# Moving the Mamba decay off TensorE and PSUM onto a DRAM round trip with broadcast loads, and re-dividing the PSUM banks and SBUF slots

A Trainium2 kernel in Tile, reviewed for correctness before it was run.

## The reference

~~~python
import numpy as np
import jax
import jax.numpy as jnp
def _softmax(x, axis=-1):
    return jax.nn.softmax(x, axis=axis)
def _gelu(x):
    return jax.nn.gelu(x, approximate=True)
def _silu(x):
    return jax.nn.silu(x)
def _sigmoid(x):
    return jax.nn.sigmoid(x)
def _layernorm(x, axis=-1, eps=1e-05):
    m = jnp.mean(x, axis=axis, keepdims=True)
    v = jnp.var(x, axis=axis, keepdims=True)
    return (x - m) / jnp.sqrt(v + eps)
def _scatter_add(tgt, idx, src, axis=0):
    return tgt.at[idx].add(src)
def _segment_sum(src, seg, n):
    return jax.ops.segment_sum(src, seg, n)
kernel_name = 'mk_hybrid_d1_jaxref_r4_f501b4'
def setup_inputs(seed: int=0):
    np.random.seed(seed)
    _w = jnp.asarray
    def _L0_attn_a_setup():
        import jax, jax.numpy as jnp
        import numpy as np
        D_MODEL = 256
        D_STATE = 16
        DT_RANK = 64
        DT_MIN = 0.001
        DT_MAX = 0.1
        key = jax.random.key(seed)
        ks = jax.random.split(key, 7)
        B, S = (2, 512)
        return {'x': jax.random.normal(ks[0], (B, S, D_MODEL), jnp.float32), 'w_in': jax.random.normal(ks[1], (D_MODEL, D_MODEL), jnp.float32) / np.sqrt(D_MODEL).astype(np.float32), 'w_x': jax.random.normal(ks[2], (D_MODEL, DT_RANK + 2 * D_STATE), jnp.float32) / np.sqrt(D_MODEL).astype(np.float32), 'w_dt': jax.random.normal(ks[3], (DT_RANK, D_MODEL), jnp.float32) / np.sqrt(DT_RANK).astype(np.float32), 'b_dt': jnp.zeros((D_MODEL,), jnp.float32), 'A_log': jax.random.normal(ks[5], (D_MODEL, D_STATE), jnp.float32) * 0.5, 'Dp': jax.random.normal(ks[6], (D_MODEL,), jnp.float32)}
    _L0_attn_a_in = _L0_attn_a_setup()
    def _L0_attn_b_setup():
        import jax, jax.numpy as jnp
        import numpy as np
        from jax import lax
        N_EMBD = 256
        N_HEAD = 16
        HEAD_DIM = N_EMBD // N_HEAD
        EPS = 1e-06
        B, T = (4, 512)
        def _feature_map(x):
            return jax.nn.elu(x) + 1.0
        key = jax.random.key(seed)
        ks = jax.random.split(key, 5)
        scale = 1.0 / np.sqrt(N_EMBD)
        return {'x': jax.random.normal(ks[0], (B, T, N_EMBD), jnp.float32), 'W_attn': jax.random.normal(ks[1], (N_EMBD, 3 * N_EMBD), jnp.float32) * scale, 'b_attn': jax.random.normal(ks[2], (3 * N_EMBD,), jnp.float32) * 0.01, 'W_proj': jax.random.normal(ks[3], (N_EMBD, N_EMBD), jnp.float32) * scale, 'b_proj': jax.random.normal(ks[4], (N_EMBD,), jnp.float32) * 0.01}
    _L0_attn_b_in = _L0_attn_b_setup()
    def _L0_ffn_setup():
        import jax, jax.numpy as jnp
        import numpy as np
        BLOCK = 16
        _GRID = jnp.array([0.0, 0.5, 1.0, 1.5, 2.0, 3.0, 4.0, 6.0], dtype=jnp.float32)
        _MID = jnp.array([0.25, 0.75, 1.25, 1.75, 2.5, 3.5, 5.0], dtype=jnp.float32)
        def fp4_quant_dequant(x):
            shape = x.shape
            xb = x.reshape(shape[:-1] + (shape[-1] // BLOCK, BLOCK))
            scale = jnp.max(jnp.abs(xb), axis=-1, keepdims=True) / 6.0
            scale = jnp.maximum(scale, jnp.float32(1e-12))
            xn = xb / scale
            idx = jnp.searchsorted(_MID, jnp.abs(xn))
            q = _GRID[idx] * jnp.sign(xn) * scale
            return q.reshape(shape)
        def fp4_linear(x, w):
            xq = fp4_quant_dequant(x)
            wq = fp4_quant_dequant(w)
            return jnp.einsum('bsk,nk->bsn', xq, wq)
        key = jax.random.key(seed)
        k1, k2, k3, k4 = jax.random.split(key, 4)
        H, I = (256, 704)
        x = jax.random.normal(k1, (4, 1024, H), dtype=jnp.float32)
        w_gate = jax.random.normal(k2, (I, H), dtype=jnp.float32) * 0.02
        w_up = jax.random.normal(k3, (I, H), dtype=jnp.float32) * 0.02
        w_down = jax.random.normal(k4, (H, I), dtype=jnp.float32) * 0.02
        return {'x': x, 'w_gate': w_gate, 'w_up': w_up, 'w_down': w_down}
    _L0_ffn_in = _L0_ffn_setup()
    _d = {'L0_attn_a_x': _L0_attn_a_in['x'], 'L0_attn_a_w_in': _L0_attn_a_in['w_in'], 'L0_attn_a_w_x': _L0_attn_a_in['w_x'], 'L0_attn_a_w_dt': _L0_attn_a_in['w_dt'], 'L0_attn_a_b_dt': _L0_attn_a_in['b_dt'], 'L0_attn_a_A_log': _L0_attn_a_in['A_log'], 'L0_attn_a_Dp': _L0_attn_a_in['Dp'], 'L0_attn_b_W_attn': _L0_attn_b_in['W_attn'], 'L0_attn_b_b_attn': _L0_attn_b_in['b_attn'], 'L0_attn_b_W_proj': _L0_attn_b_in['W_proj'], 'L0_attn_b_b_proj': _L0_attn_b_in['b_proj'], 'L0_ffn_w_gate': _L0_ffn_in['w_gate'], 'L0_ffn_w_up': _L0_ffn_in['w_up'], 'L0_ffn_w_down': _L0_ffn_in['w_down']}
    _x0 = _d['L0_attn_a_x']
    _d['L0_attn_a_x'] = jax.random.normal(jax.random.fold_in(jax.random.key(seed), 1), (16, 512, 256), dtype=_x0.dtype)
    del _x0
    return _d
def reference(L0_attn_a_x, L0_attn_a_w_in, L0_attn_a_w_x, L0_attn_a_w_dt, L0_attn_a_b_dt, L0_attn_a_A_log, L0_attn_a_Dp, L0_attn_b_W_attn, L0_attn_b_b_attn, L0_attn_b_W_proj, L0_attn_b_b_proj, L0_ffn_w_gate, L0_ffn_w_up, L0_ffn_w_down):
    def _L0_attn_a_ref(x, w_in, w_x, w_dt, b_dt, A_log, Dp):
        import jax, jax.numpy as jnp
        import numpy as np
        D_MODEL = 256
        D_STATE = 16
        DT_RANK = 64
        DT_MIN = 0.001
        DT_MAX = 0.1
        x_in = jnp.einsum('bsd,de->bse', x, w_in)
        proj = jnp.einsum('bsd,dp->bsp', x_in, w_x)
        dt_low, Bm, Cm = jnp.split(proj, [DT_RANK, DT_RANK + D_STATE], axis=-1)
        dt = jax.nn.softplus(jnp.einsum('bsr,rd->bsd', dt_low, w_dt) + b_dt) * (DT_MAX - DT_MIN) + DT_MIN
        A = -jnp.exp(A_log)
        b, s, d = x.shape
        h0 = jnp.zeros((b, d, D_STATE), x.dtype)
        dt_tm = jnp.swapaxes(dt, 0, 1)
        u_tm = jnp.swapaxes(x_in, 0, 1)
        B_tm = jnp.swapaxes(Bm, 0, 1)
        C_tm = jnp.swapaxes(Cm, 0, 1)
        def step(h, inp):
            dtt, ut, bt, ct = inp
            dA = dtt[:, :, None] * A
            barA = jnp.exp(dA)
            inp_term = jnp.einsum('bdn,bn,bd->bn', dA, bt, ut)
            h = barA * h + inp_term[:, None, :]
            y = jnp.einsum('bdn,bn->bd', h, ct) + Dp * ut
            return (h, y)
        _, ys = jax.lax.scan(step, h0, (dt_tm, u_tm, B_tm, C_tm))
        return jnp.swapaxes(ys, 0, 1)
    def _L0_attn_b_ref(x, W_attn, b_attn, W_proj, b_proj):
        import jax, jax.numpy as jnp
        import numpy as np
        from jax import lax
        N_EMBD = 256
        N_HEAD = 16
        HEAD_DIM = N_EMBD // N_HEAD
        EPS = 1e-06
        B, T = (4, 512)
        def _feature_map(x):
            return jax.nn.elu(x) + 1.0
        Bb, Tt, C = x.shape
        qkv = x @ W_attn + b_attn
        q, k, v = jnp.split(qkv, 3, axis=-1)
        def to_heads(t):
            return t.reshape(Bb, Tt, N_HEAD, HEAD_DIM).transpose(1, 0, 2, 3)
        q = _feature_map(to_heads(q))
        k = _feature_map(to_heads(k))
        v = to_heads(v)
        def step(carry, inp):
            kv, ksum = carry
            qt, kt, vt = inp
            kv = kv + kt[..., :, None] * vt[..., None, :]
            ksum = ksum + kt
            num = jnp.einsum('bhi,bhij->bhj', qt, kv)
            den = jnp.einsum('bhi,bhi->bh', qt, ksum)[..., None] + EPS
            return ((kv, ksum), num / den)
        init = (jnp.zeros((Bb, N_HEAD, HEAD_DIM, HEAD_DIM), x.dtype), jnp.zeros((Bb, N_HEAD, HEAD_DIM), x.dtype))
        _, y = lax.scan(step, init, (q, k, v))
        y = y.transpose(1, 0, 2, 3).reshape(Bb, Tt, C)
        return y @ W_proj + b_proj
    def _L0_ffn_ref(x, w_gate, w_up, w_down):
        import jax, jax.numpy as jnp
        import numpy as np
        BLOCK = 16
        _GRID = jnp.array([0.0, 0.5, 1.0, 1.5, 2.0, 3.0, 4.0, 6.0], dtype=jnp.float32)
        _MID = jnp.array([0.25, 0.75, 1.25, 1.75, 2.5, 3.5, 5.0], dtype=jnp.float32)
        def fp4_quant_dequant(x):
            shape = x.shape
            xb = x.reshape(shape[:-1] + (shape[-1] // BLOCK, BLOCK))
            scale = jnp.max(jnp.abs(xb), axis=-1, keepdims=True) / 6.0
            scale = jnp.maximum(scale, jnp.float32(1e-12))
            xn = xb / scale
            idx = jnp.searchsorted(_MID, jnp.abs(xn))
            q = _GRID[idx] * jnp.sign(xn) * scale
            return q.reshape(shape)
        def fp4_linear(x, w):
            xq = fp4_quant_dequant(x)
            wq = fp4_quant_dequant(w)
            return jnp.einsum('bsk,nk->bsn', xq, wq)
        gate = fp4_linear(x, w_gate)
        y = fp4_linear(x, w_up)
        h = jax.nn.silu(gate) * y
        return fp4_linear(h, w_down)
    x = L0_attn_a_x
    x = x + _L0_attn_a_ref(_layernorm(x, axis=-1), L0_attn_a_w_in, L0_attn_a_w_x, L0_attn_a_w_dt, L0_attn_a_b_dt, L0_attn_a_A_log, L0_attn_a_Dp)
    x = x + _L0_ffn_ref(_layernorm(x, axis=-1), L0_ffn_w_gate, L0_ffn_w_up, L0_ffn_w_down)
    x = x + _L0_attn_b_ref(_layernorm(x, axis=-1), L0_attn_b_W_attn, L0_attn_b_b_attn, L0_attn_b_W_proj, L0_attn_b_b_proj)
    x = x + _L0_ffn_ref(_layernorm(x, axis=-1), L0_ffn_w_gate, L0_ffn_w_up, L0_ffn_w_down)
    return x
_drawn_inputs = setup_inputs
def setup_inputs(seed=0):
    import zlib
    import numpy as np
    out = dict(_drawn_inputs(seed))
    spreads = {'L0_attn_a_b_dt': (0.0, 0.1)}
    factors = {'L0_attn_b_W_attn': 8.0,
     'L0_attn_b_b_attn': 8.0,
     'L0_attn_b_W_proj': 8.0,
     'L0_attn_b_b_proj': 8.0,
     'L0_ffn_w_gate': 8.0,
     'L0_ffn_w_up': 8.0,
     'L0_ffn_w_down': 8.0}
    for name, (base, spread) in spreads.items():
        noise = np.random.default_rng([zlib.crc32(name.encode()), seed]).standard_normal(out[name].shape)
        drawn = base * np.exp(spread * noise) if base else spread * noise
        out[name] = jnp.asarray(drawn.astype(out[name].dtype))
    for name, factor in factors.items():
        out[name] = (out[name] * factor).astype(out[name].dtype)
    return out
~~~

## The kernel before

This version passed the check below.

~~~python
import math
from contextlib import ExitStack
import concourse.bass as bass
import concourse.tile as tile
from concourse import mybir
from concourse.bass import ts
from concourse.masks import make_identity
from concourse._compat import with_exitstack
F32 = mybir.dt.float32
BF16 = mybir.dt.bfloat16
AF = mybir.ActivationFunctionType
ALU = mybir.AluOpType
AX = mybir.AxisListType
PSUM = bass.MemoryType.PSUM
P = 128
BLK = 16
STEP = 4194304.0
FLOOR = 8389632.0
TWELFTH = 0.08333334
@with_exitstack
def kernel_body(
    ctx: ExitStack,
    tc: tile.TileContext,
    x: bass.AP,
    w_in: bass.AP,
    w_x: bass.AP,
    w_dt: bass.AP,
    b_dt: bass.AP,
    a_log: bass.AP,
    d_skip: bass.AP,
    w_attn: bass.AP,
    b_attn: bass.AP,
    w_proj: bass.AP,
    b_proj: bass.AP,
    w_gate: bass.AP,
    w_up: bass.AP,
    w_down: bass.AP,
    out: bass.AP,
):
    nc = tc.nc
    B, S, D = x.shape
    NS = a_log.shape[1]
    R = w_dt.shape[0]
    FF = w_gate.shape[0]
    NH = 16
    HD = D // NH
    NC = S // P
    ND = D // P
    NR = (FF + P - 1) // P
    HF = FF // 2
    HB = P // HD
    G8 = P // NS
    NBAR = 2
    NV = 3
    DT_MIN, DT_MAX = 0.001, 0.1
    LN_EPS, DEN_EPS = 1e-5, 1e-6
    const = ctx.enter_context(tc.tile_pool(name="const", bufs=1))
    ps = ctx.enter_context(tc.tile_pool(name="ps", bufs=5, space=PSUM))
    ps_y = ctx.enter_context(tc.tile_pool(name="ps_y", bufs=1, space=PSUM))
    ps_a = ctx.enter_context(tc.tile_pool(name="ps_a", bufs=1, space=PSUM))
    state = {"bar": 0, "v": 0}
    def bank(name):
        return ps.tile([P, 512], F32, tag="bank", name=name)
    ident = const.tile([P, P], F32, name="ident")
    make_identity(nc, ident)
    ones = const.tile([P, P], F32, name="ones")
    nc.gpsimd.memset(ones, 1.0)
    neg_half = const.tile([P, NC], F32, name="neg_half")
    nc.gpsimd.memset(neg_half, -0.5)
    LN_C = math.exp(-DT_MIN / (DT_MAX - DT_MIN))
    half_c = const.tile([P, 1], F32, name="half_c")
    nc.gpsimd.memset(half_c, 0.5 * LN_C)
    causal = const.tile([P, P], F32, name="causal")
    nc.gpsimd.affine_select(
        out=causal, in_=ones, compare_op=ALU.is_ge, fill=0.0, base=0,
        pattern=[[1, P]], channel_multiplier=-1,
    )
    blocks = const.tile([P, HB, HD], F32, name="blocks")
    nc.gpsimd.memset(blocks, 1.0)
    nc.gpsimd.affine_select(
        out=blocks, in_=blocks, compare_op=ALU.is_ge, fill=0.0, base=0,
        pattern=[[-HD, HB], [0, HD]], channel_multiplier=1,
    )
    nc.gpsimd.affine_select(
        out=blocks, in_=blocks, compare_op=ALU.is_ge, fill=0.0, base=HD - 1,
        pattern=[[HD, HB], [0, HD]], channel_multiplier=-1,
    )
    fold32 = const.tile([P, 32], F32, name="fold32")
    nc.vector.tensor_reduce(
        fold32, ident.rearrange("p (q c) -> p c q", c=32), AX.X, ALU.add
    )
    fold8 = const.tile([P, G8], F32, name="fold8")
    nc.vector.tensor_reduce(
        fold8, ident.rearrange("p (q c) -> p c q", c=G8), AX.X, ALU.add
    )
    red = const.tile([P, 4, 32], F32, name="red")
    nc.gpsimd.memset(red, 0.0)
    for j in range(4):
        nc.vector.tensor_copy(red[:, j, j * G8 : (j + 1) * G8], fold8)
    w_in_sb = const.tile([P, ND, D], F32, name="w_in_sb")
    nc.sync.dma_start(w_in_sb, w_in.rearrange("(k p) e -> p k e", p=P))
    w_x_v = w_x.rearrange("(k p) e -> p k e", p=P)
    w_lo_sb = const.tile([P, ND, P], F32, name="w_lo_sb")
    nc.sync.dma_start(w_lo_sb[:, :, 0:R], w_x_v[:, :, 0:R])
    nc.sync.dma_start(w_lo_sb[:, :, R : 2 * R], w_x_v[:, :, 0:R])
    w_bc_sb = const.tile([P, ND, 2 * NS], F32, name="w_bc_sb")
    nc.sync.dma_start(w_bc_sb, w_x_v[:, :, R : R + 2 * NS])
    w_b_sb = const.tile([P, ND, NS, G8], F32, name="w_b_sb")
    w_c_sb = const.tile([P, ND, NS, G8], F32, name="w_c_sb")
    for k in range(ND):
        nc.gpsimd.tensor_copy(
            w_b_sb[:, k], w_bc_sb[:, k, 0:NS].unsqueeze(2).to_broadcast([P, NS, G8])
        )
        nc.gpsimd.tensor_copy(
            w_c_sb[:, k], w_bc_sb[:, k, NS : 2 * NS].unsqueeze(2).to_broadcast([P, NS, G8])
        )
    w_dt_sb = const.tile([P, P], F32, name="w_dt_sb")
    for e in range(ND):
        nc.sync.dma_start(w_dt_sb[e * R : (e + 1) * R], w_dt[:, ts(e, P)])
    b_dt_sb = const.tile([P, ND], F32, name="b_dt_sb")
    d_sb = const.tile([P, ND], F32, name="d_sb")
    b_qk_sb = const.tile([P, 2 * ND], F32, name="b_qk_sb")
    with nc.allow_non_contiguous_dma(reason="a few small vectors, once"):
        nc.scalar.dma_start(b_dt_sb, b_dt.rearrange("(k p) -> p k", p=P))
        nc.scalar.dma_start(d_sb, d_skip.rearrange("(k p) -> p k", p=P))
        nc.scalar.dma_start(b_qk_sb, b_attn[0 : 2 * D].rearrange("(k p) -> p k", p=P))
    b_row = const.tile([1, 2, D], F32, name="b_row")
    nc.scalar.dma_start(b_row[:, 0], b_attn[2 * D : 3 * D].unsqueeze(0))
    nc.scalar.dma_start(b_row[:, 1], b_proj.unsqueeze(0))
    vpads = [const.tile([P, NH // 2, 4, HD], F32, name=f"vpad{i}") for i in range(NV)]
    for t in vpads:
        nc.gpsimd.memset(t, 0.0)
    a_sb = const.tile([P, ND, NS], F32, name="a_sb")
    nc.sync.dma_start(a_sb, a_log.rearrange("(k p) n -> p k n", p=P))
    base = const.tile([P, ND, NS], F32, name="base")
    nc.gpsimd.memset(base, math.e)
    nc.gpsimd.tensor_tensor(a_sb, base, a_sb, ALU.pow)
    nc.vector.tensor_scalar(a_sb, a_sb, -1.0, None, ALU.mult)
    a_rep = const.tile([P, ND, NS, G8], F32, name="a_rep")
    for k in range(ND):
        nc.gpsimd.tensor_copy(
            a_rep[:, k], a_sb[:, k].unsqueeze(2).to_broadcast([P, NS, G8])
        )
    spread = const.tile([P, ND, 4, NS, G8], F32, name="spread")
    for e in range(ND):
        for j in range(4):
            nc.gpsimd.tensor_tensor(
                spread[:, e, j],
                a_sb[:, e].unsqueeze(2).to_broadcast([P, NS, G8]),
                fold32[:, j * G8 : (j + 1) * G8].unsqueeze(1).to_broadcast([P, NS, G8]),
                ALU.mult,
            )
    d_diag = const.tile([P, ND, P], F32, name="d_diag")
    b_relu = const.tile([P, ND], F32, name="b_relu")
    for e in range(ND):
        nc.vector.tensor_scalar(d_diag[:, e], ident, d_sb[:, e : e + 1], None, ALU.mult)
    nc.vector.tensor_scalar(b_relu, b_dt_sb, DT_MAX - DT_MIN, None, ALU.mult)
    bars = [const.tile([P, 2, S], F32, name=f"bar{i}") for i in range(NBAR)]
    for t in bars:
        nc.gpsimd.memset(t[:, :, 0:1], 0.0)
    w_qkv_sb = const.tile([P, ND, 3 * D], F32, name="w_qkv_sb")
    nc.scalar.dma_start(w_qkv_sb, w_attn.rearrange("(k p) e -> p k e", p=P))
    w_o_sb = const.tile([P, ND, D], F32, name="w_o_sb")
    nc.scalar.dma_start(w_o_sb, w_proj.rearrange("(k p) e -> p k e", p=P))
    def fp4(pool, src, n, name):
        nb = n // BLK
        amax = pool.tile([P, nb], F32, tag="q_amax", name=f"amax_{name}")
        nc.vector.tensor_reduce(
            amax, src.rearrange("p (b k) -> p b k", k=BLK), AX.X, ALU.max,
            apply_absolute_value=True,
        )
        half = pool.tile([P, nb], F32, tag="q_half", name=f"half_{name}")
        nc.vector.tensor_scalar(half, amax, -TWELFTH, -0.5e-12, ALU.mult, ALU.min)
        inv = pool.tile([P, nb], F32, tag="q_inv", name=f"inv_{name}")
        nc.vector.reciprocal(inv, half)
        def blk(t):
            return t.rearrange("p (b k) -> p b k", k=BLK)
        v = pool.tile([P, n], F32, tag="q_v", name=f"v_{name}")
        nc.vector.tensor_tensor(
            blk(v), blk(src), inv.unsqueeze(2).to_broadcast([P, nb, BLK]), ALU.mult
        )
        big = pool.tile([P, n], BF16, tag="q_big", name=f"big_{name}")
        nc.scalar.activation(big, v, AF.Abs, scale=STEP)
        nc.vector.scalar_tensor_tensor(v, big, FLOOR, v, ALU.max, ALU.subtract)
        nc.vector.scalar_tensor_tensor(v, big, FLOOR, v, ALU.max, ALU.subtract)
        nc.vector.tensor_tensor(
            blk(src), blk(v), half.unsqueeze(2).to_broadcast([P, nb, BLK]), ALU.mult
        )
    wgT = const.tile([P, ND, FF], F32, name="wgT")
    wuT = const.tile([P, ND, FF], F32, name="wuT")
    wdT = const.tile([P, NR, D], F32, name="wdT")
    NF = FF // P
    TAIL = FF - NF * P
    with tc.tile_pool(name="prep", bufs=2) as prep:
        for w, wT, nm in ((w_gate, wgT, "g"), (w_up, wuT, "u")):
            raw = prep.tile([P, NR, D], F32, tag="raw", name=f"raw_{nm}")
            nc.sync.dma_start(
                raw[:, 0:NF, :], w[0 : NF * P, :].rearrange("(r p) d -> p r d", p=P)
            )
            if TAIL:
                nc.gpsimd.memset(raw[:, NF, :], 0.0)
                nc.sync.dma_start(raw[0:TAIL, NF, :], w[NF * P :, :])
            fp4(prep, raw.rearrange("p r d -> p (r d)"), NR * D, f"w{nm}")
            for k in range(ND):
                for r0 in range(0, NR, 4):
                    r1 = min(r0 + 4, NR)
                    width = min(r1 * P, FF) - r0 * P
                    pt = bank(f"pt_{nm}_{k}_{r0}")
                    for r in range(r0, r1):
                        nc.tensor.transpose(
                            pt[:, ts(r - r0, P)], raw[:, r, ts(k, P)], ident
                        )
                    nc.scalar.copy(wT[:, k, r0 * P : r0 * P + width], pt[:, :width])
        raw_d = prep.tile([P, ND, FF], F32, tag="raw", name="raw_d")
        nc.sync.dma_start(raw_d, w_down.rearrange("(k p) f -> p k f", p=P))
        fp4(prep, raw_d.rearrange("p k f -> p (k f)"), ND * FF, "wd")
        for r in range(NR):
            rows = min(P, FF - r * P)
            pt = bank(f"pt_d_{r}")
            for k in range(ND):
                nc.tensor.transpose(
                    pt[:rows, ts(k, P)], raw_d[:, k, r * P : r * P + rows], ident
                )
            nc.scalar.copy(wdT[:rows, r, :], pt[:rows, :D])
    xp = ctx.enter_context(tc.tile_pool(name="xp", bufs=3))
    small = ctx.enter_context(tc.tile_pool(name="small", bufs=2))
    one = ctx.enter_context(tc.tile_pool(name="one", bufs=1))
    att = ctx.enter_context(tc.tile_pool(name="att", bufs=2))
    acts = [ctx.enter_context(tc.tile_pool(name=f"act{i}", bufs=1)) for i in range(2)]
    def layernorm(i, xt, name):
        stats = small.tile(
            [P, NC, nc.vector.BN_STATS_DIM], F32, tag=f"stats{i}", name=f"st_{name}"
        )
        mv = small.tile([P, NC, nc.vector.BN_AGGR_DIM], F32, tag=f"mv{i}", name=f"mv_{name}")
        for c in range(NC):
            nc.vector.bn_stats(stats[:, c, :], xt[:, c, :])
            nc.vector.bn_aggr(mv[:, c, :], stats[:, c, :])
        var = small.tile([P, NC], F32, tag=f"var{i}", name=f"var_{name}")
        nc.vector.tensor_scalar(var, mv[:, :, 1], LN_EPS, None, ALU.add)
        rstd = small.tile([P, NC], F32, tag=f"rstd{i}", name=f"rstd_{name}")
        nc.gpsimd.tensor_tensor(rstd, var, neg_half, ALU.pow)
        xn = acts[i].tile([P, NC, D], F32, tag="xn", name=f"xn_{name}")
        for c in range(NC):
            nc.vector.tensor_scalar(
                xn[:, c, :], xt[:, c, :], mv[:, c, 0:1], rstd[:, c : c + 1],
                ALU.subtract, ALU.mult,
            )
        return xn
    def to_features(i, t, name):
        tT = acts[i].tile([P, ND, S], F32, tag="tT", name=f"tT_{name}")
        for k in range(ND):
            pt = bank(f"pt_{name}_{k}")
            for c in range(NC):
                nc.tensor.transpose(pt[:, ts(c, P)], t[:, c, ts(k, P)], ident)
            nc.scalar.copy(tT[:, k, :], pt)
        return tT
    def mamba(b, xt):
        xn = layernorm(0, xt, f"m{b}")
        yield 4
        xnT = to_features(0, xn, f"m{b}")
        yield 1
        u = one.tile([P, ND, S], F32, tag="u", name=f"u_{b}")
        for e in range(ND):
            pu = bank(f"pu_{b}_{e}")
            for k in range(ND):
                nc.tensor.matmul(
                    pu, w_in_sb[:, k, ts(e, P)], xnT[:, k, :],
                    start=(k == 0), stop=(k == ND - 1),
                )
            nc.scalar.copy(u[:, e, :], pu)
        yield 1
        def from_u(w, name):
            p = bank(f"{name}_{b}")
            for k in range(ND):
                nc.tensor.matmul(
                    p, w[:, k], u[:, k, :], start=(k == 0), stop=(k == ND - 1)
                )
            return p
        low = one.tile([P, S], F32, tag="low", name=f"low_{b}")
        nc.scalar.copy(low, from_u(w_lo_sb, "plo"))
        soft = one.tile([P, ND, S], F32, tag="soft", name=f"soft_{b}")
        dt = one.tile([P, ND, S], F32, tag="dt", name=f"dt_{b}")
        pz = [bank(f"pz_{b}_{e}") for e in range(ND)]
        for e in range(ND):
            nc.tensor.matmul(
                pz[e], w_dt_sb[e * R : (e + 1) * R], low[e * R : (e + 1) * R],
                start=True, stop=True,
            )
        for e in range(ND):
            nc.scalar.activation(soft[:, e, :], pz[e], AF.Abs, bias=b_dt_sb[:, e : e + 1])
            nc.scalar.activation(
                dt[:, e, :], pz[e], AF.Relu, bias=b_relu[:, e : e + 1], scale=DT_MAX - DT_MIN
            )
        nc.scalar.activation(soft, soft, AF.Tanh, scale=0.5)
        nc.scalar.activation(soft, soft, AF.Ln, bias=half_c, scale=0.5 * LN_C)
        nc.vector.scalar_tensor_tensor(dt, soft, DT_MIN - DT_MAX, dt, ALU.mult, ALU.add)
        yield 2
        bm = one.tile([P, S], F32, tag="bm", name=f"bm_{b}")
        nc.scalar.copy(bm, from_u(w_b_sb.rearrange("p k n i -> p k (n i)"), "pbm"))
        cm = one.tile([P, S], F32, tag="cm", name=f"cm_{b}")
        nc.scalar.copy(cm, from_u(w_c_sb.rearrange("p k n i -> p k (n i)"), "pcm"))
        dtu = one.tile([P, ND, S], F32, tag="soft", name=f"dtu_{b}")
        nc.gpsimd.tensor_tensor(dtu, dt, u, ALU.mult)
        pg = bank(f"pg_{b}")
        for k in range(ND):
            nc.tensor.matmul(
                pg, a_rep[:, k].rearrange("p n i -> p (n i)"), dtu[:, k, :],
                start=(k == 0), stop=(k == ND - 1),
            )
        inp = one.tile([P, 2, S], F32, tag="inp", name=f"inp_{b}")
        nc.vector.tensor_tensor(
            inp, bm.unsqueeze(1).to_broadcast([P, 2, S]),
            pg.unsqueeze(1).to_broadcast([P, 2, S]), ALU.mult,
        )
        yield 2
        yT = one.tile([P, ND, S], F32, tag="soft", name=f"yT_{b}")
        def decay(e, j, q0):
            da = ps_a.tile([P, 2, S], F32, tag="da", name=f"da_{b}_{e}_{j}_{q0}")
            for i in range(2):
                rows = slice(32 * (q0 + i), 32 * (q0 + i) + 32)
                nc.tensor.matmul(
                    da[:, i, :], spread[rows, e, j].rearrange("p n i -> p (n i)"),
                    dt[rows, e, :], start=True, stop=True,
                )
            bar = bars[state["bar"] % NBAR]
            state["bar"] += 1
            nc.scalar.activation(bar[:, :, 1:S], da[:, :, 1:S], AF.Exp, scale=0.5)
            nc.scalar.activation(bar[:, :, 1:S], bar[:, :, 1:S], AF.Square)
            return bar
        steps = [(e, j, q0) for e in range(ND) for j in range(4) for q0 in (0, 2)]
        ahead = decay(*steps[0])
        for at, (e, j, q0) in enumerate(steps):
            bar = ahead
            if at + 1 < len(steps):
                ahead = decay(*steps[at + 1])
            if j == 0 and q0 == 0:
                py = ps_y.tile([P, S], F32, tag="y", name=f"py_{b}_{e}")
                nc.tensor.matmul(py, d_diag[:, e], u[:, e, :], start=True, stop=False)
            h = one.tile([P, 2, S], F32, tag="hs", name=f"h_{b}_{e}_{j}_{q0}", bufs=2)
            nc.vector.tensor_tensor_scan(
                h.rearrange("p i t -> p (i t)"), bar.rearrange("p i t -> p (i t)"),
                inp.rearrange("p i t -> p (i t)"), 0.0, ALU.mult, ALU.add,
            )
            nc.vector.tensor_tensor(h, h, cm.unsqueeze(1).to_broadcast([P, 2, S]), ALU.mult)
            for i in range(2):
                rows = slice(32 * (q0 + i), 32 * (q0 + i) + 32)
                nc.tensor.matmul(
                    py[rows, :], red[:, j, :], h[:, i, :], start=False, stop=(j == 3)
                )
            if j == 3 and q0 == 2:
                nc.scalar.copy(yT[:, e, :], py)
            yield 3.5
        for c in range(0, NC, 2):
            pt = bank(f"pt_y_{b}_{c}")
            for i in range(2):
                for e in range(ND):
                    nc.tensor.transpose(
                        pt[:, ts(i * ND + e, P)], yT[:, e, ts(c + i, P)], ident
                    )
            nc.vector.tensor_tensor(
                xt[:, c : c + 2, :], xt[:, c : c + 2, :],
                pt.rearrange("p (c d) -> p c d", d=D), ALU.add,
            )
        yield 1.5
    def ffn(i, nm, xt):
        act = acts[i]
        xq = layernorm(i, xt, nm)
        yield 4
        fp4(act, xq.rearrange("p c d -> p (c d)"), NC * D, nm)
        yield 7
        xqT = to_features(i, xq, nm)
        yield 1
        def hidden(c):
            h = act.tile([P, FF], F32, tag="h", name=f"h_{nm}_{c}", bufs=2)
            for f in range(2):
                cols = ts(f, HF)
                pg = bank(f"pg_{nm}_{c}_{f}")
                pu = bank(f"pu_{nm}_{c}_{f}")
                for pw, wT in ((pg, wgT), (pu, wuT)):
                    for k in range(ND):
                        nc.tensor.matmul(
                            pw[:, :HF], xqT[:, k, ts(c, P)], wT[:, k, cols],
                            start=(k == 0), stop=(k == ND - 1),
                        )
                sg = act.tile([P, HF], F32, tag="sg", name=f"sg_{nm}_{c}_{f}", bufs=2)
                nc.scalar.activation(sg, pg[:, :HF], AF.Tanh, scale=0.5)
                nc.vector.scalar_tensor_tensor(
                    sg, sg, 1.0, pg[:, :HF], ALU.add, ALU.mult
                )
                nc.vector.scalar_tensor_tensor(
                    h[:, cols], sg, 0.5, pu[:, :HF], ALU.mult, ALU.mult
                )
                yield 1
            fp4(act, h, FF, f"{nm}_{c}")
            hs.append(h)
            yield 5
        def down(c, h):
            hqT = act.tile([P, NR, P], F32, tag="hqT", name=f"hqT_{nm}_{c}", bufs=2)
            for r0 in range(0, NR, 4):
                r1 = min(r0 + 4, NR)
                pt = bank(f"pt_h_{nm}_{c}_{r0}")
                for r in range(r0, r1):
                    rows = min(P, FF - r * P)
                    nc.tensor.transpose(
                        pt[:rows, ts(r - r0, P)], h[:, r * P : r * P + rows], ident
                    )
                full = min(r1, NF)
                nc.scalar.copy(
                    hqT[:, r0:full, :],
                    pt[:, : (full - r0) * P].rearrange("p (r t) -> p r t", t=P),
                )
                if r1 > NF:
                    nc.scalar.copy(hqT[:TAIL, NF, :], pt[:TAIL, ts(NF - r0, P)])
            po = bank(f"po_{nm}_{c}")
            for r in range(NR):
                rows = min(P, FF - r * P)
                nc.tensor.matmul(
                    po[:, :D], hqT[:rows, r, :], wdT[:rows, r, :],
                    start=(r == 0), stop=(r == NR - 1),
                )
            nc.vector.tensor_tensor(xt[:, c, :], xt[:, c, :], po[:, :D], ALU.add)
        hs = []
        yield from hidden(0)
        for c in range(NC):
            if c + 1 < NC:
                yield from hidden(c + 1)
            down(c, hs[c])
            yield 0.5
    def place(h):
        return h % 4, 2 * (h % HB // 4) + h // HB
    def attention(b, xt):
        xn = layernorm(1, xt, f"a{b}")
        yield 4
        xnT = to_features(1, xn, f"a{b}")
        yield 1
        qk = []
        for side in range(2):
            ft = att.tile([P, ND, S], F32, tag=f"qk{side}", name=f"qk_{b}_{side}", bufs=1)
            for e in range(ND):
                je = side * ND + e
                pz = bank(f"pqk_{b}_{je}")
                for k in range(ND):
                    nc.tensor.matmul(
                        pz, w_qkv_sb[:, k, ts(je, P)], xnT[:, k, :],
                        start=(k == 0), stop=(k == ND - 1),
                    )
                bias = b_qk_sb[:, je : je + 1]
                ep = att.tile([P, ND, S], F32, tag="ep", name=f"ep_{b}_{je}", bufs=1)
                nc.scalar.activation(ep[:, 0, :], pz, AF.Exp, bias=bias)
                nc.scalar.activation(ep[:, 1, :], pz, AF.Relu, bias=bias)
                nc.vector.scalar_tensor_tensor(
                    ft[:, e, :], ep[:, 0, :], 1.0, ep[:, 1, :], ALU.min, ALU.add
                )
                yield 0.7
            qk.append(ft)
        qf, kf = qk
        heads = []
        for side, ft in enumerate(qk):
            hd = att.tile([P, NH // 4, S], F32, tag=f"hd{side}", name=f"hd_{b}_{side}", bufs=1)
            for g in range(4):
                for half in range(2):
                    f0 = (g + 4 * half) * HD
                    nc.sync.dma_start(
                        hd[32 * g : 32 * g + HD, 2 * half : 2 * half + 2, :],
                        ft[f0 : f0 + HD, :, :],
                    )
            heads.append(hd)
        qh, kh = heads
        yield 1
        run = att.tile([P, ND, S], F32, tag="ep", name=f"run_{b}", bufs=1)
        for e in range(ND):
            nc.vector.tensor_tensor_scan(
                run[:, e, :], kf[:, e, :], kf[:, e, :], 0.0, ALU.add, ALU.max
            )
        nc.gpsimd.tensor_tensor(run, run, qf, ALU.mult)
        pden = bank(f"pden_{b}")
        for c in range(NC):
            for e in range(ND):
                nc.tensor.matmul(
                    pden[:, c * NH + e * HB : c * NH + (e + 1) * HB],
                    run[:, e, ts(c, P)], blocks[:, :, 0], start=True, stop=True,
                )
        den = small.tile([P, NC * NH], F32, tag="den", name=f"den_{b}")
        nc.vector.tensor_scalar(den, pden[:, : NC * NH], DEN_EPS, None, ALU.add)
        nc.vector.reciprocal(den, den)
        yield 4
        def scores(c):
            tok = ts(c, P)
            pv = bank(f"pv_{b}_{c}")
            for k in range(ND):
                nc.tensor.matmul(
                    pv[:, :D], xnT[:, k, tok], w_qkv_sb[:, k, 2 * D : 3 * D],
                    start=(k == 0), stop=False,
                )
            nc.tensor.matmul(pv[:, :D], ones[0:1, :], b_row[:, 0], start=False, stop=True)
            vp = vpads[state["v"] % NV]
            state["v"] += 1
            nc.scalar.copy(
                vp[:, :, 0:4:3, :], pv[:, :D].rearrange("p (a b i) -> p a b i", b=2, i=HD)
            )
            sm = [None] * 4
            for pair in ((0, 1), (2, 3)):
                psc = {g: bank(f"psc_{b}_{c}_{g}") for g in pair}
                for s in range(NH // 4):
                    for g in pair:
                        rows = slice(32 * g, 32 * g + HD)
                        nc.tensor.matmul(
                            psc[g][:, ts(s, P)], kh[rows, s, tok], qh[rows, s, tok],
                            start=True, stop=True,
                        )
                for g in pair:
                    sm[g] = att.tile(
                        [P, NH // 4, P], F32, tag="sm", name=f"sm_{b}_{c}_{g}", bufs=6
                    )
                    nc.vector.tensor_tensor(
                        sm[g], psc[g].rearrange("p (s t) -> p s t", t=P),
                        causal.unsqueeze(1).to_broadcast([P, NH // 4, P]), ALU.mult,
                    )
                yield 1.4
            ready.append((vp, sm))
        kv = [None]
        def attend(c, vp, sm):
            tok = ts(c, P)
            pn = bank(f"pn_{b}_{c}")[:, : ND * P].rearrange("p (e t) -> p e t", t=P)
            for e in range(ND):
                if c > 0:
                    nc.tensor.matmul(
                        pn[:, e, :], kv[0][:, e, :], qf[:, e, tok], start=(e == 0), stop=False
                    )
                for odd in range(2):
                    for q in range(4):
                        h = e * HB + 2 * q + odd
                        g, slot = place(h)
                        nc.tensor.matmul(
                            pn[32 * q : 32 * q + 32, e, :],
                            vp[:, h // 2, 2 * odd : 2 * odd + 2, :], sm[g][:, slot, :],
                            start=(c == 0 and e == 0 and odd == 0),
                            stop=(e == ND - 1 and odd == 1),
                        )
            num = att.tile([P, ND, P], F32, tag="num", name=f"num_{b}_{c}")
            nc.scalar.copy(num, pn)
            dx = att.tile([P, ND * HB, HD], F32, tag="dx", name=f"dx_{b}_{c}")
            nc.gpsimd.tensor_copy(
                dx, den[:, c * NH : (c + 1) * NH].unsqueeze(2).to_broadcast([P, NH, HD])
            )
            pr = bank(f"pr_{b}_{c}")[:, : ND * P].rearrange("p (e t) -> p e t", t=P)
            for e in range(ND):
                nc.tensor.transpose(
                    pr[:, e, :], dx[:, e * HB : (e + 1) * HB, :].rearrange("p h i -> p (h i)"),
                    ident,
                )
            yT = att.tile([P, ND, P], F32, tag="yTc", name=f"yT_{b}_{c}")
            nc.vector.tensor_tensor(yT, num, pr, ALU.mult)
            if c < NC - 1:
                pk = bank(f"pk_{b}_{c}")
                for e in range(ND):
                    nc.tensor.transpose(pk[:, ts(e, P)], kf[:, e, tok], ident)
                kt = att.tile([P, D], F32, tag="kt", name=f"kt_{b}_{c}")
                nc.scalar.copy(kt, pk[:, :D])
                pkv = bank(f"pkv_{b}_{c}")[:, :D].rearrange("p (e t) -> p e t", t=P)
                if c > 0:
                    nc.tensor.matmul(pkv, ident, kv[0], start=True, stop=False)
                for e in range(ND):
                    nc.tensor.matmul(
                        pkv[:, e, :], kt[:, ts(e, P)], vp[:, 4 * e : 4 * e + 4, 0:4:3, :],
                        start=(c == 0 and e == 0), stop=(e == ND - 1),
                    )
                kv[0] = att.tile([P, ND, P], F32, tag="kv", name=f"kv_{b}_{c}")
                nc.vector.tensor_tensor(
                    kv[0], pkv,
                    blocks.rearrange("p h i -> p (h i)").unsqueeze(1).to_broadcast([P, ND, P]),
                    ALU.mult,
                )
            return yT
        def project(c, yT):
            po = bank(f"pro_{b}_{c}")
            for e in range(ND):
                nc.tensor.matmul(
                    po[:, :D], yT[:, e, :], w_o_sb[:, e, :], start=(e == 0), stop=False
                )
            nc.tensor.matmul(po[:, :D], ones[0:1, :], b_row[:, 1], start=False, stop=True)
            nc.vector.tensor_tensor(xt[:, c, :], xt[:, c, :], po[:, :D], ALU.add)
        ready = []
        yield from scores(0)
        for c in range(NC):
            if c + 1 < NC:
                yield from scores(c + 1)
            yT = attend(c, *ready[c])
            yield 1
            project(c, yT)
            yield 0.5
    def load(b):
        xt = xp.tile([P, NC, D], F32, tag="x", name=f"x_{b}")
        nc.sync.dma_start(xt, x[b].rearrange("(c p) d -> p c d", p=P))
        return xt
    def first(b, xt):
        yield from mamba(b, xt)
        yield from ffn(0, f"f{b}", xt)
    def second(b, xt):
        yield from attention(b, xt)
        yield from ffn(1, f"g{b}", xt)
        nc.sync.dma_start(out[b].rearrange("(c p) d -> p c d", p=P), xt)
    FIRST, SECOND = 111.0, 73.0
    def by_turns(halves):
        done = [0.0] * len(halves)
        alive = list(range(len(halves)))
        while alive:
            i = min(alive, key=lambda i: done[i] / halves[i][1])
            try:
                done[i] += next(halves[i][0])
            except StopIteration:
                alive.remove(i)
    xs = [load(0)]
    by_turns([(first(0, xs[0]), FIRST)])
    for b in range(B):
        halves = [(second(b, xs[b]), SECOND)]
        if b + 1 < B:
            xs.append(load(b + 1))
            halves.append((first(b + 1, xs[b + 1]), FIRST))
        by_turns(halves)
_INS = [
    'L0_attn_a_x', 'L0_attn_a_w_in', 'L0_attn_a_w_x', 'L0_attn_a_w_dt', 'L0_attn_a_b_dt',
    'L0_attn_a_A_log', 'L0_attn_a_Dp', 'L0_attn_b_W_attn', 'L0_attn_b_b_attn',
    'L0_attn_b_W_proj', 'L0_attn_b_b_proj', 'L0_ffn_w_gate', 'L0_ffn_w_up', 'L0_ffn_w_down',
]
def kernel(**inputs):
    import numpy as _np
    import concourse.bacc as _bacc
    import concourse.tile as _tile
    from concourse import mybir as _mybir
    from concourse.bass_utils import run_bass_kernel_spmd as _run
    nc = _bacc.Bacc("TRN2", target_bir_lowering=False, num_devices=1)
    arrays, args = {}, []
    for name in _INS:
        a = _np.ascontiguousarray(inputs[name])
        arrays[f"in_{name}_dram"] = a
        args.append(nc.dram_tensor(f"in_{name}_dram", a.shape, _mybir.dt.from_np(a.dtype), kind="ExternalInput").ap())
    shape = arrays["in_L0_attn_a_x_dram"].shape
    args.append(nc.dram_tensor("out_0_dram", shape, _mybir.dt.float32, kind="ExternalOutput").ap())
    with _tile.TileContext(nc) as tc:
        kernel_body(tc, *args)
    r = _run(nc, [arrays], core_ids=[0])
    return r.results[0]["out_0_dram"]
~~~

## The change

The Mamba decay no longer replicates `dt` across states with one-hot matmuls. It stores `dt` once per batch in a DRAM tile, loads it back broadcast over the 16 states, and lets ScalarE apply A through a per-partition `scale`. The two PSUM banks this frees go to the shared pool, which lets attention issue the scores of all four row groups together. Shared tags and smaller buffer counts in attention pay for the new SBUF tiles.

~~~diff
--- before.py
+++ after.py
@@ -50,15 +50,19 @@
     HF = FF // 2
     HB = P // HD
     G8 = P // NS
     NBAR = 2
-    NV = 3
+    NSP = 3
+    NV = 2
+    NSM = 5
     DT_MIN, DT_MAX = 0.001, 0.1
     LN_EPS, DEN_EPS = 1e-5, 1e-6
     const = ctx.enter_context(tc.tile_pool(name="const", bufs=1))
-    ps = ctx.enter_context(tc.tile_pool(name="ps", bufs=5, space=PSUM))
+    ps = ctx.enter_context(tc.tile_pool(name="ps", bufs=7, space=PSUM))
     ps_y = ctx.enter_context(tc.tile_pool(name="ps_y", bufs=1, space=PSUM))
-    ps_a = ctx.enter_context(tc.tile_pool(name="ps_a", bufs=1, space=PSUM))
+    dram = ctx.enter_context(
+        tc.tile_pool(name="dram", bufs=2, space=bass.MemoryType.DRAM)
+    )
     state = {"bar": 0, "v": 0}
     def bank(name):
         return ps.tile([P, 512], F32, tag="bank", name=name)
     ident = const.tile([P, P], F32, name="ident")
@@ -84,12 +88,8 @@
     nc.gpsimd.affine_select(
         out=blocks, in_=blocks, compare_op=ALU.is_ge, fill=0.0, base=HD - 1,
         pattern=[[HD, HB], [0, HD]], channel_multiplier=-1,
     )
-    fold32 = const.tile([P, 32], F32, name="fold32")
-    nc.vector.tensor_reduce(
-        fold32, ident.rearrange("p (q c) -> p c q", c=32), AX.X, ALU.add
-    )
     fold8 = const.tile([P, G8], F32, name="fold8")
     nc.vector.tensor_reduce(
         fold8, ident.rearrange("p (q c) -> p c q", c=G8), AX.X, ALU.add
     )
@@ -140,17 +140,19 @@
     for k in range(ND):
         nc.gpsimd.tensor_copy(
             a_rep[:, k], a_sb[:, k].unsqueeze(2).to_broadcast([P, NS, G8])
         )
-    spread = const.tile([P, ND, 4, NS, G8], F32, name="spread")
-    for e in range(ND):
-        for j in range(4):
-            nc.gpsimd.tensor_tensor(
-                spread[:, e, j],
-                a_sb[:, e].unsqueeze(2).to_broadcast([P, NS, G8]),
-                fold32[:, j * G8 : (j + 1) * G8].unsqueeze(1).to_broadcast([P, NS, G8]),
-                ALU.mult,
-            )
+    NG = D // G8
+    a_col = const.tile([P, NG], F32, name="a_col")
+    with nc.allow_non_contiguous_dma(reason="A by states and features, once"):
+        for n in range(NS):
+            nc.sync.dma_start(
+                a_col[n * G8 : (n + 1) * G8], a_log[:, n].rearrange("(g i) -> i g", i=G8)
+            )
+    base_col = const.tile([P, NG], F32, name="base_col")
+    nc.gpsimd.memset(base_col, math.e)
+    nc.gpsimd.tensor_tensor(a_col, base_col, a_col, ALU.pow)
+    nc.vector.tensor_scalar(a_col, a_col, -0.5, None, ALU.mult)
     d_diag = const.tile([P, ND, P], F32, name="d_diag")
     b_relu = const.tile([P, ND], F32, name="b_relu")
     for e in range(ND):
         nc.vector.tensor_scalar(d_diag[:, e], ident, d_sb[:, e : e + 1], None, ALU.mult)
@@ -275,9 +277,9 @@
                 nc.tensor.matmul(
                     p, w[:, k], u[:, k, :], start=(k == 0), stop=(k == ND - 1)
                 )
             return p
-        low = one.tile([P, S], F32, tag="low", name=f"low_{b}")
+        low = one.tile([P, S], F32, tag="bm", name=f"low_{b}")
         nc.scalar.copy(low, from_u(w_lo_sb, "plo"))
         soft = one.tile([P, ND, S], F32, tag="soft", name=f"soft_{b}")
         dt = one.tile([P, ND, S], F32, tag="dt", name=f"dt_{b}")
         pz = [bank(f"pz_{b}_{e}") for e in range(ND)]
@@ -293,8 +295,14 @@
             )
         nc.scalar.activation(soft, soft, AF.Tanh, scale=0.5)
         nc.scalar.activation(soft, soft, AF.Ln, bias=half_c, scale=0.5 * LN_C)
         nc.vector.scalar_tensor_tensor(dt, soft, DT_MIN - DT_MAX, dt, ALU.mult, ALU.add)
+        dd = dram.tile([ND, 2, 32, 2, S], F32, tag="dt", name=f"dd_{b}")
+        for e in range(ND):
+            for q in range(4):
+                nc.sync.dma_start(
+                    dd[e, q // 2, :, q % 2, :], dt[32 * q : 32 * q + 32, e, :]
+                )
         yield 2
         bm = one.tile([P, S], F32, tag="bm", name=f"bm_{b}")
         nc.scalar.copy(bm, from_u(w_b_sb.rearrange("p k n i -> p k (n i)"), "pbm"))
         cm = one.tile([P, S], F32, tag="cm", name=f"cm_{b}")
@@ -306,48 +314,59 @@
             nc.tensor.matmul(
                 pg, a_rep[:, k].rearrange("p n i -> p (n i)"), dtu[:, k, :],
                 start=(k == 0), stop=(k == ND - 1),
             )
-        inp = one.tile([P, 2, S], F32, tag="inp", name=f"inp_{b}")
+        inp = one.tile([P, 2, S], F32, tag="dt", name=f"inp_{b}")
         nc.vector.tensor_tensor(
             inp, bm.unsqueeze(1).to_broadcast([P, 2, S]),
             pg.unsqueeze(1).to_broadcast([P, 2, S]), ALU.mult,
         )
         yield 2
         yT = one.tile([P, ND, S], F32, tag="soft", name=f"yT_{b}")
-        def decay(e, j, q0):
-            da = ps_a.tile([P, 2, S], F32, tag="da", name=f"da_{b}_{e}_{j}_{q0}")
-            for i in range(2):
-                rows = slice(32 * (q0 + i), 32 * (q0 + i) + 32)
-                nc.tensor.matmul(
-                    da[:, i, :], spread[rows, e, j].rearrange("p n i -> p (n i)"),
-                    dt[rows, e, :], start=True, stop=True,
-                )
+        def spread(e, j, q0):
+            sp = one.tile([P, 2, S], F32, tag="sp", name=f"sp_{b}_{e}_{j}_{q0}", bufs=NSP)
+            src = dd[e, q0 // 2, j * G8 : (j + 1) * G8].rearrange("i q t -> i (q t)")
+            nc.sync.dma_start(
+                sp.rearrange("p q t -> p (q t)"),
+                src.unsqueeze(0).to_broadcast([NS, G8, 2 * S]),
+            )
+            return sp
+        def decay(sp, e, j, q0):
             bar = bars[state["bar"] % NBAR]
             state["bar"] += 1
-            nc.scalar.activation(bar[:, :, 1:S], da[:, :, 1:S], AF.Exp, scale=0.5)
+            for i in range(2):
+                g = 16 * e + 4 * (q0 + i) + j
+                nc.scalar.activation(
+                    bar[:, i, 1:S], sp[:, i, 1:S], AF.Exp, scale=a_col[:, g : g + 1]
+                )
             nc.scalar.activation(bar[:, :, 1:S], bar[:, :, 1:S], AF.Square)
             return bar
         steps = [(e, j, q0) for e in range(ND) for j in range(4) for q0 in (0, 2)]
-        ahead = decay(*steps[0])
+        sps = [spread(*steps[at]) for at in range(NSP - 1)]
+        ahead = decay(sps[0], *steps[0])
         for at, (e, j, q0) in enumerate(steps):
             bar = ahead
+            if at + NSP - 1 < len(steps):
+                sps.append(spread(*steps[at + NSP - 1]))
             if at + 1 < len(steps):
-                ahead = decay(*steps[at + 1])
+                ahead = decay(sps[at + 1], *steps[at + 1])
             if j == 0 and q0 == 0:
                 py = ps_y.tile([P, S], F32, tag="y", name=f"py_{b}_{e}")
                 nc.tensor.matmul(py, d_diag[:, e], u[:, e, :], start=True, stop=False)
-            h = one.tile([P, 2, S], F32, tag="hs", name=f"h_{b}_{e}_{j}_{q0}", bufs=2)
+            h = one.tile([P, 2, S], F32, tag="hs", name=f"h_{b}_{e}_{j}_{q0}", bufs=3)
             nc.vector.tensor_tensor_scan(
                 h.rearrange("p i t -> p (i t)"), bar.rearrange("p i t -> p (i t)"),
                 inp.rearrange("p i t -> p (i t)"), 0.0, ALU.mult, ALU.add,
             )
             nc.vector.tensor_tensor(h, h, cm.unsqueeze(1).to_broadcast([P, 2, S]), ALU.mult)
-            for i in range(2):
-                rows = slice(32 * (q0 + i), 32 * (q0 + i) + 32)
-                nc.tensor.matmul(
-                    py[rows, :], red[:, j, :], h[:, i, :], start=False, stop=(j == 3)
-                )
+            if q0 == 0:
+                h0 = h
+            else:
+                for q in range(4):
+                    nc.tensor.matmul(
+                        py[32 * q : 32 * q + 32, :], red[:, j, :], (h0, h)[q // 2][:, q % 2, :],
+                        start=False, stop=(j == 3),
+                    )
             if j == 3 and q0 == 2:
                 nc.scalar.copy(yT[:, e, :], py)
             yield 3.5
         for c in range(0, NC, 2):
@@ -497,27 +516,26 @@
             state["v"] += 1
             nc.scalar.copy(
                 vp[:, :, 0:4:3, :], pv[:, :D].rearrange("p (a b i) -> p a b i", b=2, i=HD)
             )
-            sm = [None] * 4
-            for pair in ((0, 1), (2, 3)):
-                psc = {g: bank(f"psc_{b}_{c}_{g}") for g in pair}
-                for s in range(NH // 4):
-                    for g in pair:
-                        rows = slice(32 * g, 32 * g + HD)
-                        nc.tensor.matmul(
-                            psc[g][:, ts(s, P)], kh[rows, s, tok], qh[rows, s, tok],
-                            start=True, stop=True,
-                        )
-                for g in pair:
-                    sm[g] = att.tile(
-                        [P, NH // 4, P], F32, tag="sm", name=f"sm_{b}_{c}_{g}", bufs=6
-                    )
-                    nc.vector.tensor_tensor(
-                        sm[g], psc[g].rearrange("p (s t) -> p s t", t=P),
-                        causal.unsqueeze(1).to_broadcast([P, NH // 4, P]), ALU.mult,
-                    )
-                yield 1.4
+            yield 0.1
+            psc = [bank(f"psc_{b}_{c}_{g}") for g in range(4)]
+            for s in range(NH // 4):
+                for g in range(4):
+                    rows = slice(32 * g, 32 * g + HD)
+                    nc.tensor.matmul(
+                        psc[g][:, ts(s, P)], kh[rows, s, tok], qh[rows, s, tok],
+                        start=True, stop=True,
+                    )
+            sm = []
+            for g in range(4):
+                t = att.tile([P, NH // 4, P], F32, tag="sm", name=f"sm_{b}_{c}_{g}", bufs=NSM)
+                nc.vector.tensor_tensor(
+                    t, psc[g].rearrange("p (s t) -> p s t", t=P),
+                    causal.unsqueeze(1).to_broadcast([P, NH // 4, P]), ALU.mult,
+                )
+                sm.append(t)
+            yield 2.8
             ready.append((vp, sm))
         kv = [None]
         def attend(c, vp, sm):
             tok = ts(c, P)
@@ -536,11 +554,11 @@
                             vp[:, h // 2, 2 * odd : 2 * odd + 2, :], sm[g][:, slot, :],
                             start=(c == 0 and e == 0 and odd == 0),
                             stop=(e == ND - 1 and odd == 1),
                         )
-            num = att.tile([P, ND, P], F32, tag="num", name=f"num_{b}_{c}")
+            num = att.tile([P, ND, P], F32, tag="num", name=f"num_{b}_{c}", bufs=1)
             nc.scalar.copy(num, pn)
-            dx = att.tile([P, ND * HB, HD], F32, tag="dx", name=f"dx_{b}_{c}")
+            dx = att.tile([P, ND * HB, HD], F32, tag="dx", name=f"dx_{b}_{c}", bufs=1)
             nc.gpsimd.tensor_copy(
                 dx, den[:, c * NH : (c + 1) * NH].unsqueeze(2).to_broadcast([P, NH, HD])
             )
             pr = bank(f"pr_{b}_{c}")[:, : ND * P].rearrange("p (e t) -> p e t", t=P)
@@ -548,15 +566,15 @@
                 nc.tensor.transpose(
                     pr[:, e, :], dx[:, e * HB : (e + 1) * HB, :].rearrange("p h i -> p (h i)"),
                     ident,
                 )
-            yT = att.tile([P, ND, P], F32, tag="yTc", name=f"yT_{b}_{c}")
+            yT = att.tile([P, ND, P], F32, tag="yTc", name=f"yT_{b}_{c}", bufs=1)
             nc.vector.tensor_tensor(yT, num, pr, ALU.mult)
             if c < NC - 1:
                 pk = bank(f"pk_{b}_{c}")
                 for e in range(ND):
                     nc.tensor.transpose(pk[:, ts(e, P)], kf[:, e, tok], ident)
-                kt = att.tile([P, D], F32, tag="kt", name=f"kt_{b}_{c}")
+                kt = att.tile([P, D], F32, tag="kt", name=f"kt_{b}_{c}", bufs=1)
                 nc.scalar.copy(kt, pk[:, :D])
                 pkv = bank(f"pkv_{b}_{c}")[:, :D].rearrange("p (e t) -> p e t", t=P)
                 if c > 0:
                     nc.tensor.matmul(pkv, ident, kv[0], start=True, stop=False)
~~~

## The check

The check is the build for the chip, then a run in the instruction-level simulator with its race detector on. The run must end, and the outputs must be finite and agree with the reference within bounds. The ways it can end:

A. it passes
B. a data race: two accesses to the same memory (SBUF, PSUM or DRAM) that nothing orders, a PSUM bank conflict among them
C. a semaphore race: a wait that different increments can meet, or an increment or clear that is not ordered with a wait and can change what the wait sees
D. deadlock or hang: instructions wait on each other for ever, whether the build finds the cycle, the simulator stops, or the run times out
E. NaN or inf turns up in an output or on the way
F. wrong values: finite, but they differ from the reference by more than the check allows
G. a read of memory that was never written or still holds another tile's data, or an access out of bounds
H. the build refuses the kernel: no space, an operand or instruction that the hardware rules do not allow, or a check of the builder such as low-precision accumulation
I. the chip stops the program with an error

## The review, before the run

**Broadcast load through DRAM (least trusted).**
- `dd[e, q // 2, :, q % 2, :]` receives `dt[32 * q : 32 * q + 32, e, :]`. Two values of e and four of q fill all of [2, 2, 32, 2, 512], so no byte is left unwritten.
- `spread` reads rows `j * G8 : (j + 1) * G8`. Flattened, the source [16, 8, 1024] runs n, i, (q t), and the destination [128, 1024] runs p = 8n + i. So `sp[8n+i, q', t]` holds dt of feature 128e + 32(q0+q') + 8j + i.
- The two sides have equal element counts but different shapes. No other DMA in the kernel does this, so a builder that demands equal shapes would refuse it.
- The SBUF side keeps all 128 partitions in dim 0. That satisfies the rule in the Trainium skill's "DMA: Bandwidth & Descriptors" that partitions come from dim 0 alone. The same page picks the engine count from each side's slowest dim separately (here 128 and 16).
- Stores and loads use a pool tile, so the read-after-write carries semaphores.

**A in the new layout.** `a_col[n * G8 : (n + 1) * G8]` takes `a_log[:, n]` as `(g i) -> i g`, so column g holds feature 8g + i. With `g = 16 * e + 4 * (q0 + i) + j`, that is 128e + 32q + 8j + i, the feature in `sp`. The factor -0.5, then Exp and Square, gives exp(A·dt) as before. A per-partition `scale` is a legal ACTIVATE operand.

**sp, bars and hs slots.**
- Trip `at` issues load at+2 into three slots. It needs sp(at-1), whose Exp was issued in trip at-2.
- `decay` for at+1 overwrites the bar of at-1, whose scan is already issued. Column 0 stays zero because every write covers `1:S`.
- `h0` survives one extra step, and `bufs=3` covers it.

**py accumulation.** `(h0, h)[q // 2][:, q % 2, :]` maps q = 0..3 to the right halves. The `d_diag` matmul still opens the bank with `start=True`. Each quadrant receives j = 0..3 and stops at j = 3. `yT` is copied after the last matmul.

**Shared tags.**
- `low` and `bm` share a slot, and the `pz` matmuls that read `low` come before the copy into `bm`.
- `inp` takes the slot of `dt`. The last readers of `dt` are the eight stores and `dtu`, all issued before `inp`, and the release waits for the stores too.

**PSUM.** 7 + 1 = 8 banks, against 5 + 1 + 2 before. The four `psc` row groups write four different banks. This satisfies the skill's "PSUM — Partial Sum Buffer" rule against different row tiles sharing a bank at once.

**Slot deadlock over `sm`.**
- `scores(c + 1)` asks for four tiles while `scores(c)` holds four of the five slots. One mask can run; three wait for `attend(c)`, which comes later in the code and keeps three `psc` banks occupied.
- Four banks remain. `pn` needs one, and its operands (`vp`, the old `sm`, `kv`, `qf`) are all earlier work.
- Of the PSUM tags, the other half-batch shares only `bank`. It holds two banks in typical places (`pz`, or `pg` with `pu`) and can drain them.
- The old version had the same forward wait: 8 tiles on 6 slots, two banks stuck of five.

**Other reduced buffers.**
- With `NV = 2`, `scores(c + 1)` overwrites the pad of c-1, whose `attend` is already issued.
- `num`, `dx` and `kt` die inside one `attend`. `yTc` dies in `project(c)`, before `attend(c + 1)`.

**SBUF per partition.** Saved: 4096 (`spread`) + 128 (`fold32`) + 2048 (`vpad`) + 2048 (`sm`) + 2048 (`low`) + 4096 (`inp`) + 4096 (four attention tags) = 18560 bytes. Added: 12288 (`sp`) + 4096 (`hs`) + 256 (`a_col`, `base_col`) = 16640. It shrinks.

**Numerics.** A one-hot fp32 matmul becomes a direct product with the same A. Only rounding-level changes reach the FP4 stages.

Chances: A 0.69, B 0.03, C 0.01, D 0.05, E 0.01, F 0.05, G 0.03, H 0.12, I 0.01.

Forecast: A

## The result

The version passed the check. It also gave the right result on a Trainium2 chip.

## An earlier try

An earlier version of this change was refused by the build:

~~~text
ValueError: Not enough space for pool "act1" with 29 kb per partition, max_allocated=0 in MemoryType.SB. There was 17.625 kb per partition left
  Pool allocated at kernel.py:231
  line 655, in kernel: kernel_body(tc, *args)
~~~

From that version to this one:

~~~diff
--- before.py
+++ after.py
@@ -52,8 +52,8 @@
     G8 = P // NS
     NBAR = 2
     NSP = 3
-    NV = 3
-    NSM = 6
+    NV = 2
+    NSM = 5
     DT_MIN, DT_MAX = 0.001, 0.1
     LN_EPS, DEN_EPS = 1e-5, 1e-6
     const = ctx.enter_context(tc.tile_pool(name="const", bufs=1))
@@ -278,7 +278,7 @@
                     p, w[:, k], u[:, k, :], start=(k == 0), stop=(k == ND - 1)
                 )
             return p
-        low = one.tile([P, S], F32, tag="low", name=f"low_{b}")
+        low = one.tile([P, S], F32, tag="bm", name=f"low_{b}")
         nc.scalar.copy(low, from_u(w_lo_sb, "plo"))
         soft = one.tile([P, ND, S], F32, tag="soft", name=f"soft_{b}")
         dt = one.tile([P, ND, S], F32, tag="dt", name=f"dt_{b}")
@@ -296,8 +296,12 @@
         nc.scalar.activation(soft, soft, AF.Tanh, scale=0.5)
         nc.scalar.activation(soft, soft, AF.Ln, bias=half_c, scale=0.5 * LN_C)
         nc.vector.scalar_tensor_tensor(dt, soft, DT_MIN - DT_MAX, dt, ALU.mult, ALU.add)
-        dd = dram.tile([D, S], F32, tag="dt", name=f"dd_{b}")
-        nc.sync.dma_start(dd.rearrange("(e p) t -> p e t", p=P), dt)
+        dd = dram.tile([ND, 2, 32, 2, S], F32, tag="dt", name=f"dd_{b}")
+        for e in range(ND):
+            for q in range(4):
+                nc.sync.dma_start(
+                    dd[e, q // 2, :, q % 2, :], dt[32 * q : 32 * q + 32, e, :]
+                )
         yield 2
         bm = one.tile([P, S], F32, tag="bm", name=f"bm_{b}")
         nc.scalar.copy(bm, from_u(w_b_sb.rearrange("p k n i -> p k (n i)"), "pbm"))
@@ -311,7 +315,7 @@
                 pg, a_rep[:, k].rearrange("p n i -> p (n i)"), dtu[:, k, :],
                 start=(k == 0), stop=(k == ND - 1),
             )
-        inp = one.tile([P, 2, S], F32, tag="inp", name=f"inp_{b}")
+        inp = one.tile([P, 2, S], F32, tag="dt", name=f"inp_{b}")
         nc.vector.tensor_tensor(
             inp, bm.unsqueeze(1).to_broadcast([P, 2, S]),
             pg.unsqueeze(1).to_broadcast([P, 2, S]), ALU.mult,
@@ -320,10 +324,10 @@
         yT = one.tile([P, ND, S], F32, tag="soft", name=f"yT_{b}")
         def spread(e, j, q0):
             sp = one.tile([P, 2, S], F32, tag="sp", name=f"sp_{b}_{e}_{j}_{q0}", bufs=NSP)
-            src = dd.rearrange("(e q j i) t -> e j i q t", q=4, j=4, i=G8)[e, j, :, q0 : q0 + 2]
+            src = dd[e, q0 // 2, j * G8 : (j + 1) * G8].rearrange("i q t -> i (q t)")
             nc.sync.dma_start(
-                sp.rearrange("(n i) q t -> n i q t", i=G8),
-                src.unsqueeze(0).to_broadcast([NS, G8, 2, S]),
+                sp.rearrange("p q t -> p (q t)"),
+                src.unsqueeze(0).to_broadcast([NS, G8, 2 * S]),
             )
             return sp
         def decay(sp, e, j, q0):
@@ -551,9 +555,9 @@
                             start=(c == 0 and e == 0 and odd == 0),
                             stop=(e == ND - 1 and odd == 1),
                         )
-            num = att.tile([P, ND, P], F32, tag="num", name=f"num_{b}_{c}")
+            num = att.tile([P, ND, P], F32, tag="num", name=f"num_{b}_{c}", bufs=1)
             nc.scalar.copy(num, pn)
-            dx = att.tile([P, ND * HB, HD], F32, tag="dx", name=f"dx_{b}_{c}")
+            dx = att.tile([P, ND * HB, HD], F32, tag="dx", name=f"dx_{b}_{c}", bufs=1)
             nc.gpsimd.tensor_copy(
                 dx, den[:, c * NH : (c + 1) * NH].unsqueeze(2).to_broadcast([P, NH, HD])
             )
@@ -563,13 +567,13 @@
                     pr[:, e, :], dx[:, e * HB : (e + 1) * HB, :].rearrange("p h i -> p (h i)"),
                     ident,
                 )
-            yT = att.tile([P, ND, P], F32, tag="yTc", name=f"yT_{b}_{c}")
+            yT = att.tile([P, ND, P], F32, tag="yTc", name=f"yT_{b}_{c}", bufs=1)
             nc.vector.tensor_tensor(yT, num, pr, ALU.mult)
             if c < NC - 1:
                 pk = bank(f"pk_{b}_{c}")
                 for e in range(ND):
                     nc.tensor.transpose(pk[:, ts(e, P)], kf[:, e, tok], ident)
-                kt = att.tile([P, D], F32, tag="kt", name=f"kt_{b}_{c}")
+                kt = att.tile([P, D], F32, tag="kt", name=f"kt_{b}_{c}", bufs=1)
                 nc.scalar.copy(kt, pk[:, :D])
                 pkv = bank(f"pkv_{b}_{c}")[:, :D].rearrange("p (e t) -> p e t", t=P)
                 if c > 0:
~~~

## Which parts matter

Each of these was run through the same check:

- the change without its part at lines 345 to 519 (from `for i in range(2):`) of the kernel before: passed the check

## Why

**SBUF space: the earlier try decides it.** That build asked 29 KB for `act1` with 17.625 KB left, so it was 11.375 KB short.
- The diff from there frees 2 KB each from `vpad` (`NV = 2`), `sm` (`NSM = 5`) and `low`. It frees 4 KB from `inp`, and 1 KB each from `num`, `dx`, `yTc` and `kt`. The total is 14 KB, leaving 2.625 KB.
- The run without lines 345 to 519 keeps `sm` at `bufs=6`. It saves 12 KB, leaves 0.625 KB by the same count, and passed.

**The broadcast load.** The eight stores fill every element of `dd[e, q // 2, :, q % 2, :]`. The load repeats rows `j * G8 : (j + 1) * G8` of `dd[e, q0 // 2]` with `src.unsqueeze(0).to_broadcast([NS, G8, 2 * S])`, so partition 8n + i gets state n and feature 128e + 32(q0 + q') + 8j + i. `g = 16 * e + 4 * (q0 + i) + j` names the same feature in `a_col`. With i outside n, or with j and q exchanged in `g`, the values would be finite and wrong (not run). `dd` and `sp` are pool tiles, so Tile orders store, load and slot reuse.

**`inp` in the slot of `dt`.** The last readers of `dt` are the stores and `nc.gpsimd.tensor_tensor(dtu, dt, u, ALU.mult)`, both before `inp` in the code. This became possible because `decay` now reads `sp`. Had `decay` still read `dt[rows, e, :]`, `inp` would wait for the last decay. That decay needs a `bar` that is released only by a scan reading `inp`, which closes a cycle (not run). `low` and `bm` are safe in the same way, since the `pz` matmuls precede the copy into `bm`.

**`sm`, five slots for eight tiles.** `scores(c)` comes first, then `scores(c + 1)`, then `attend(c)`.
- The tiles of `scores(c)` are the holders and `attend(c)` is their last reader. One mask of `scores(c + 1)` gets the fifth slot. The other three wait for `attend(c)` and keep three `psc` banks.
- Four of the seven banks remain, and `pn` needs one.
- The other half adds no `bank` tile there. The score and attend loop runs from 12.8 to 30.4 of 73, which is about 19 to 46 of the other half's 111. Its sixteen steps span 10 to 66 and write only `py` in PSUM.
- With three `sm` slots, the fourth mask of `scores(c)` would wait for an `attend(c)` that needs it (not run).

**`h0` held over a step.** The four matmuls after the second `h` release both tiles. Two `hs` slots would still move. With one, `h` would wait for the two matmuls that read `h0` (not run).

**`py`.** The `d_diag` matmul opens the bank with `start=True` over all quadrants, and every later matmul has `start=False`. By the Trainium skill's "PSUM — Partial Sum Buffer", a second opening matmul would clear the written bits of its quadrants and overwrite the sums already there.

**`vpads`.** `scores(c + 1)` overwrites the pad read by `attend(c - 1)`, which is earlier in the code. With `NV = 1` it would overwrite the pad of c before `attend(c)` reads it (not run).

**What the evidence does not settle.** The run without lines 345 to 519 shows that the rest stands without the new `py` and score order. The other parts were not taken out one at a time. The earlier try stopped at the pool, so whether its whole-`dt` store and four-dimensional load would have worked is unknown.

## On a chip

The version gave the right result on a Trainium2 chip, so that program is not in doubt there for the runs made. Nothing printed here shows whether the simulator would report matmuls from different row tiles that collide in a PSUM bank; the Trainium skill's "PSUM — Partial Sum Buffer" says this raises an error or gives silently wrong sums, and the code gives each of the four row groups its own `psc` bank. The chip run of the variant without lines 345 to 519 is not shown.

## The review in hindsight

The forecast was right. Three steps carried it: the feature index traced through `dd`, `sp` and `a_col`; the slot count for `sm` ("One mask can run; three wait for `attend(c)`"); and the SBUF sum, 18560 bytes saved against 16640 added. That sum is consistent with the earlier try's shortage of 11.375 KB if the kernel before had 0.75 KB to spare.

One step was loose. The review said of the other half: "It holds two banks in typical places (`pz`, or `pg` with `pu`) and can drain them." That was not counted. Adding up the `yield` values against `FIRST, SECOND = 111.0, 73.0` puts the other half inside its sixteen Mamba steps throughout the score loop, where it writes no `bank` tile. The conclusion stood, but on a weaker ground than the code offers.

The 0.12 on a build refusal rested mainly on the unequal shapes of the `sp` load. The builder took them.

## What to carry to other kernels

When two tiles share the one slot of a tag to save space, list the last reader of the first tile and the first write of the second in code order; a reader that comes later and depends on the second tile closes a cycle. When a later stage releases slots that an earlier-coded stage waits for, count the banks the waiting stage keeps and check that the releasing stage still gets those it needs. Add up the bytes per partition of every new buffer before building: here an earlier try fell 11.375 KB short, and cuts of 14 KB closed the gap.
